# A change to a kernel

A Trainium2 kernel in Tile for eight cores. Each change is traced through the code before it is run; then its result is given, and at the end why.

## The inputs

From the reference program:

~~~python
kernel_name = 'mk_cond_resid_d4_seqx_r2_b9a6c9'
~~~

The reference program's inputs, by name, type and shape, before any split over the cores:

~~~text
x: bfloat16 [128, 128, 2048]
cond_128: bfloat16 [128, 128]
fside_S_0: bfloat16 [128]
L0_cond_weight: bfloat16 [128, 32, 9]
L0_cond_c_weight: bfloat16 [128, 128]
L1_cond_W0: bfloat16 [128, 128]
L1_cond_b0: bfloat16 [128]
L1_cond_W1: bfloat16 [128, 128]
L1_cond_b1: bfloat16 [128]
L1_cond_W2: bfloat16 [128, 8]
L1_cond_b2: bfloat16 [8]
L1_cond_weight: bfloat16 [8, 128, 128, 1]
L1_cond_bias_k: bfloat16 [8, 128]
L2_cond_W0: bfloat16 [128, 128]
L2_cond_b0: bfloat16 [128]
L2_cond_W1: bfloat16 [128, 128]
L2_cond_b1: bfloat16 [128]
L2_cond_W2: bfloat16 [128, 8]
L2_cond_b2: bfloat16 [8]
L2_cond_weight: bfloat16 [8, 128, 128, 1]
L2_cond_bias_k: bfloat16 [8, 128]
L3_cond_weight: bfloat16 [128, 32, 9]
L3_cond_c_weight: bfloat16 [128, 128]
~~~

## The kernel

This version passes the check below.

~~~python
from contextlib import ExitStack
from concourse import bass, mybir
from concourse.libnrt import ArmIdentity, get_dma_mask_from_physical
from concourse.masks import make_identity
NB = 18
NSLOT = 4
NRING = 9
NARMS = 128
L = 2048
H = L // 4
BF = mybir.dt.bfloat16
F32 = mybir.dt.float32
ACTF = mybir.ActivationFunctionType
ALU = mybir.AluOpType
AX = mybir.AxisListType
ET = mybir.EngineType
def input_shard_spec():
    return {}
def _routes():
    arms = [ArmIdentity(k, n=NARMS) for k in range(NARMS)]
    return {a.logical: a for a in arms}
def kernel(tc, ins, outs):
    nc = tc.nc
    out = outs[0]
    x = ins["x"]
    with ExitStack() as es:
        pool = es.enter_context(tc.tile_pool(name="keep", bufs=1))
        pbig = es.enter_context(tc.tile_pool(name="pbig", bufs=6, space=bass.MemoryType.PSUM))
        psml = es.enter_context(tc.tile_pool(name="psml", bufs=2, space=bass.MemoryType.PSUM))
        def ps_small(shape, dt, name):
            return psml.tile(shape, dt, name=name, tag="psml")
        def pbig_tile(name, shape=(128, H), dt=F32):
            return pbig.tile(list(shape), dt, name=name, tag="pbig")
        def sb(name, shape, dt=BF, tag=None):
            return pool.tile(shape, dt, name=name, tag=tag or name)
        def pair(name, shape, dt=BF):
            return [sb(f"{name}{i}", shape, dt) for i in range(2)]
        rbuf = sb("rbuf", [128, NSLOT, 7, L])
        o_ring = [sb(f"o{i}", [128, L]) for i in range(NRING)]
        xn = pair("xn", [128, L])
        X_t = pair("X", [128, 4, 514])
        P_t = pair("P", [128, 4, 514])
        y_t = pair("y", [128, 4, H])
        acc_t = pair("acc", [128, 128], F32)
        acc_odd = sb("acc_odd", [128, 128], F32)
        m0_t = pair("m0", [128, 128])
        m1_t = pair("m1", [128, 128])
        MT_t = pair("MT", [128, 128])
        bm_t = pair("bm", [128, 4], F32)
        ident = sb("ident", [128, 128])
        cond = sb("cond", [128, 128])
        W0 = pair("W0", [128, 128])
        W1 = pair("W1", [128, 128])
        W2 = sb("W2", [128, 2, 8])
        brow = sb("brow", [1, 5, 128])
        b2row = sb("b2row", [1, 2, 8])
        bk = sb("bk", [8, 2, 128])
        wn = pair("wn", [128, 32, 9])
        wp = pair("wp", [128, 16, 32])
        cw = pair("cw", [128, 128])
        wk = pair("wk", [128, 8, 128])
        w2T = sb("w2T", [128, 8, 128])
        Wt = pair("Wt", [128, 12, 128])
        onesb = sb("onesb", [1, 128])
        warm = sb("warm", [1, 8], F32)
        S = sb("S", [128, 4, 32])
        G = sb("G", [128, 4], F32)
        condT = sb("condT", [128, NB])
        bias = sb("bias", [128, 2, NB], F32)
        ex = sb("ex", [128, 2, NB, 8], F32)
        att = sb("att", [128, 2, NB, 8], F32)
        rs = sb("rs", [128, 2, NB], F32)
        bkT = sb("bkT", [128, 2, 8], F32)
        bv = sb("bv", [128, 2, NB], F32)
        b1v = sb("b1v", [128, NB])
        b2rep = sb("b2rep", [128, 4, NB], F32)
        dg = o_ring[NRING - 1][:].rearrange("p (i k c) -> p i k c", i=2, k=8)
        zeros = o_ring[0]
        ident_sq = ident[:, 0:128]
        def load_x(r, p):
            b = p * 2 + r if r < 2 else p * 16 + (r - 2)
            nc.sync.dma_start(out=xn[r % 2][:], in_=x[bass.ds(b, 1), :, :].rearrange("o c l -> (o c) l"))
        def load_wk(i):
            nc.sync.dma_start(
                out=wk[i][:],
                in_=ins[f"L{i + 1}_cond_weight"][:, :, :, :].rearrange("k o i u -> o k (i u)"),
            )
        phys = _routes()
        es.enter_context(tc.manual_schedule())
        nc.vector.memset(zeros[:, 0:128], 0.0)
        nc.scalar.dma_start(out=cond[:], in_=ins["cond_128"][:, :])
        nc.scalar.activation(warm[:], zeros[0:1, 0:8], ACTF.Gelu)
        nc.sync.dma_start(out=wn[0][:], in_=ins["L0_cond_weight"][:, :, :])
        pid_sp = nc.sync.partition_id()
        for i in (0, 1):
            nc.scalar.dma_start(out=W0[i][:], in_=ins[f"L{i + 1}_cond_W0"][:, :])
        for i in (0, 1):
            nc.sync.dma_start(out=W1[i][:], in_=ins[f"L{i + 1}_cond_W1"][:, :])
        for i in (0, 1):
            nc.sync.dma_start(out=W2[:, i, :], in_=ins[f"L{i + 1}_cond_W2"][:, :])
        load_x(0, pid_sp)
        for i, ln in ((0, "L0"), (1, "L3")):
            nc.sync.dma_start(out=cw[i][:], in_=ins[f"{ln}_cond_c_weight"][:, :])
        load_wk(0)
        load_wk(1)
        load_x(1, pid_sp)
        for i in (0, 1):
            nc.gpsimd.dma_start(out=brow[:, i, :], in_=ins[f"L{i + 1}_cond_b0"][:].unsqueeze(0))
        make_identity(nc, ident_sq)
        for i in (0, 1):
            nc.gpsimd.dma_start(out=brow[:, 2 + i, :], in_=ins[f"L{i + 1}_cond_b1"][:].unsqueeze(0))
        for i in (0, 1):
            nc.gpsimd.dma_start(out=b2row[:, i, :], in_=ins[f"L{i + 1}_cond_b2"][:].unsqueeze(0))
        nc.gpsimd.dma_start(out=brow[:, 4, :], in_=ins["fside_S_0"][:].unsqueeze(0))
        for i in (0, 1):
            nc.gpsimd.dma_start(out=bk[:, i, :], in_=ins[f"L{i + 1}_cond_bias_k"][:, :])
        nc.gpsimd.dma_start(out=wn[1][:], in_=ins["L3_cond_weight"][:, :, :])
        pid_v = nc.vector.partition_id()
        nc.vector.memset(onesb[:], 1.0)
        for w in wp:
            nc.vector.memset(w[:, 0:3, :], 0.0)
            nc.vector.memset(w[:, 12:16, :], 0.0)
        for P in X_t + P_t:
            nc.vector.memset(P[:, :, 0:1], 0.0)
            nc.vector.memset(P[:, :, 513:514], 0.0)
        nc.vector.memset(G[:], 0.0)
        for g in range(4):
            nc.vector.memset(G[32 * g : 32 * g + 32, g : g + 1], 1.0)
        def warm_pe(n):
            pz = ps_small([128, 128], F32, "pz")
            for _ in range(n):
                nc.tensor.matmul(pz[:], lhsT=zeros[:, 0:128], rhs=zeros[:, 0:128], start=True, stop=True)
        def evac(eng, o, i, b=None):
            if eng == "A":
                if b is None:
                    nc.scalar.copy(o, i)
                else:
                    nc.scalar.activation(o, i, ACTF.Identity, bias=b)
            elif b is None:
                nc.vector.tensor_copy(o, i)
            else:
                nc.vector.tensor_scalar(o, i, b, None, op0=ALU.add)
        def wp_fill(i, eng):
            eng.tensor_copy(wp[i][:, 3:12, :], wn[i][:].rearrange("p c t -> p t c"))
            eng.tensor_tensor(wp[i][:, 7, :], wp[i][:, 7, :], S[:, 0, :], op=ALU.add)
        def conv_weights(i, engs):
            for a in range(0, 12, 4):
                pw = pbig_tile("pw", (128, 4, 128), BF)
                for b in range(4):
                    nc.tensor.transpose(
                        pw[:, b, :],
                        wp[i][:, a + b : a + b + 4, :].rearrange("p t c -> p (t c)"),
                        ident_sq,
                    )
                evac(engs[a // 4], Wt[i][:, a : a + 4, :], pw[:])
        cwT = sb("cwT", [128, 2, 128], tag="wn0")
        def conv_bias_in():
            pc = ps_small([128, 2, 128], BF, "pc")
            for i in (0, 1):
                nc.tensor.transpose(pc[:, i, :], cw[i][:], ident_sq)
            nc.vector.tensor_copy(cwT[:], pc[:])
        def conv_bias():
            pb = ps_small([128, 2, NB], F32, "pb")
            for i in (0, 1):
                nc.tensor.matmul(pb[:, i, :], lhsT=cwT[:, i, :], rhs=condT[:], start=True, stop=False)
                nc.tensor.matmul(
                    pb[:, i, :], lhsT=brow[:, 4, :], rhs=onesb[:, 0:NB], start=False, stop=True
                )
            nc.vector.tensor_copy(bias[:], pb[:])
        def mlp(W, rhs, rows, h):
            ph = ps_small([128, 2, NB], F32, "ph")
            for i in (0, 1):
                nc.tensor.matmul(ph[:, i, :], lhsT=W[i][:], rhs=rhs(i), start=True, stop=False)
                nc.tensor.matmul(
                    ph[:, i, :], lhsT=brow[:, rows + i, :], rhs=onesb[:, 0:NB], start=False, stop=True
                )
            nc.scalar.activation(h[:], ph[:], ACTF.Gelu)
        def logits():
            lg = ps_small([128, 2, NB + 1, 8], F32, "lg")
            for i in (0, 1):
                for r in range(NB):
                    nc.tensor.matmul(
                        lg[:, i, r, :],
                        lhsT=h2[:, i, r : r + 1].broadcast_to([128, 128]),
                        rhs=W2[:, i, :],
                        start=True,
                        stop=True,
                    )
            return lg
        def logits_bias(lg):
            for i in (0, 1):
                nc.tensor.matmul(lg[:, i, NB, :], lhsT=onesb[:], rhs=b2row[:, i, :], start=True, stop=True)
        def shifted_logits(lg):
            mx = sb("mx", [128, 2, NB], F32)
            d = sb("d", [128, 2, NB, 8], F32)
            bb = sb("bb", [128, 2, 8], F32)
            nc.vector.tensor_copy(bb[:], lg[:, :, NB, :])
            nc.vector.tensor_tensor(
                d[:], lg[:, :, 0:NB, :], bb[:].unsqueeze(2).broadcast_to([128, 2, NB, 8]), op=ALU.add
            )
            nc.vector.tensor_reduce(mx[:], d[:], axis=AX.X, op=ALU.max)
            nc.vector.tensor_tensor(
                d[:], d[:], mx[:].unsqueeze(3).broadcast_to([128, 2, NB, 8]), op=ALU.subtract
            )
            return d
        def normalise():
            sm = sb("mx", [128, 2, NB], F32)
            nc.vector.tensor_reduce(sm[:], ex[:], axis=AX.X, op=ALU.add)
            nc.vector.reciprocal(rs[:], sm[:])
        def attention():
            nc.vector.tensor_tensor(
                att[:], ex[:], rs[:].unsqueeze(3).broadcast_to([128, 2, NB, 8]), op=ALU.mult
            )
        def mix_bias():
            pr = sb("pr", [128, 2, NB, 8], F32, tag="d")
            nc.vector.tensor_tensor(
                pr[:], att[:], bkT[:].unsqueeze(2).broadcast_to([128, 2, NB, 8]), op=ALU.mult
            )
            nc.vector.tensor_reduce(bv[:], pr[:], axis=AX.X, op=ALU.add)
            nc.vector.tensor_copy(b1v[:], bv[:, 0, :])
            gb = sb("gb", [128, 4, NB])
            nc.vector.tensor_tensor(
                gb[:],
                G[:].unsqueeze(2).broadcast_to([128, 4, NB]),
                bv[:, 1, :].unsqueeze(1).broadcast_to([128, 4, NB]),
                op=ALU.mult,
            )
            return gb
        def mix_bias_mm(gb):
            p4 = ps_small([128, 4, NB], F32, "p4")
            nc.tensor.matmul(p4[:], lhsT=S[:].rearrange("p a b -> p (a b)"), rhs=gb[:], start=True, stop=True)
            nc.vector.tensor_copy(b2rep[:], p4[:])
        def mats_mm(r):
            m0, m1, MT, bm = m0_t[r % 2], m1_t[r % 2], MT_t[r % 2], bm_t[r % 2]
            pm = ps_small([128, 132], F32, "pm")
            nc.tensor.matmul(pm[:, 0:128], lhsT=m0[:, 0:128], rhs=m1[:], start=True, stop=True)
            for g in range(4):
                for j in range(4):
                    nc.tensor.matmul(
                        pm[32 * j : 32 * j + 32, 128 + g : 129 + g],
                        lhsT=m1[:, 32 * g : 32 * g + 32],
                        rhs=b1v[:, r : r + 1],
                        start=True,
                        stop=True,
                    )
            nc.scalar.copy(MT[:], pm[:, 0:128])
            nc.vector.tensor_tensor(bm[:], pm[:, 128:132], b2rep[:, :, r], op=ALU.add)
        def stt_ops(r):
            ops = []
            for k in range(8):
                for i, w in ((0, wk[0]), (1, w2T)):
                    m = (m0_t, m1_t)[i][r % 2][:, 0:128]
                    acc = acc_t[i]
                    def op(i=i, k=k, w=w, m=m, acc=acc):
                        nc.vector.scalar_tensor_tensor(
                            m if k == 7 else acc[:],
                            w[:, k, :],
                            att[:, i, r, k : k + 1],
                            ident_sq if k == 0 else acc[:],
                            op0=ALU.mult,
                            op1=ALU.add,
                        )
                    ops.append(op)
            return ops
        queue = []
        def pop(n):
            for _ in range(min(n, len(queue))):
                queue.pop(0)()
        def poly_g(r, g, eng):
            ps = pbig_tile("psx")
            xv = xn[r % 2][:].rearrange("p (m j) -> p j m", j=4)
            for j in range(4):
                nc.tensor.matmul(
                    ps[32 * j : 32 * j + 32, :],
                    lhsT=ident[:, 32 * g : 32 * g + 32],
                    rhs=xv[:, j, :],
                    start=True,
                    stop=True,
                )
            evac(eng, X_t[r % 2][:, g, 1:513], ps[:])
        def conv_jp(i, r, jp, eng, lo=0, hi=H):
            src = (X_t, P_t)[i][r % 2]
            if i == 0:
                dst = y_t[r % 2][:, jp, lo:hi]
            else:
                dst = o_ring[r % NRING][:].rearrange("p (m j) -> p m j", j=4)[:, lo:hi, jp]
            ps = pbig_tile("psc")
            for s in range(3):
                for g in range(4):
                    nc.tensor.matmul(
                        ps[32 * g : 32 * g + 32, 0 : hi - lo],
                        lhsT=Wt[i][:, 4 * s - jp + 3, 32 * g : 32 * g + 32],
                        rhs=src[:, g, s + lo : s + hi],
                        start=s == 0,
                        stop=s == 2,
                    )
            evac(eng, dst, ps[:, 0 : hi - lo], bias[:, i, r : r + 1])
        def mix_g(r, g, eng, lo=0, hi=H):
            y, MT, bm = y_t[r % 2], MT_t[r % 2], bm_t[r % 2]
            ps = pbig_tile("psm")
            for j in range(4):
                nc.tensor.matmul(
                    ps[32 * j : 32 * j + 32, 0 : hi - lo],
                    lhsT=MT[:, 32 * g : 32 * g + 32],
                    rhs=y[:, j, lo:hi],
                    start=True,
                    stop=True,
                )
            evac(eng, P_t[r % 2][:, g, 1 + lo : 1 + hi], ps[:, 0 : hi - lo], bm[:, g : g + 1])
        def body(r, hi):
            for g in range(4):
                mix_g(r, g, "ADAA"[g])
                if g == 1:
                    pop(4)
            if r + 1 < hi:
                for jp in range(4):
                    conv_jp(0, r + 1, jp, "ADAA"[jp])
                    if jp == 1:
                        pop(4)
            if r + 2 < hi:
                for g in range(4):
                    poly_g(r + 2, g, "ADAA"[g])
                    if g == 1:
                        pop(4)
                if r + 4 < hi:
                    load_x(r + 4, pid)
            for jp in range(4):
                conv_jp(1, r, jp, "ADAA"[jp])
                if jp == 1:
                    pop(16)
                    if r + 1 < hi:
                        mats_mm(r + 1)
            if r + 2 < hi:
                queue.extend(stt_ops(r + 2))
        warm_pe(21)
        for g in range(4):
            q = slice(32 * g, 32 * g + 32)
            nc.vector.tensor_copy(S[q, :, :], ident[q, q].unsqueeze(1).broadcast_to([32, 4, 32]))
        wp_fill(0, nc.vector)
        pt = ps_small([128, 128], BF, "pt")
        nc.tensor.transpose(pt[:], cond[:], ident_sq)
        nc.vector.tensor_copy(condT[:, 0:2], pt[:, bass.ds(pid_v * 2, 2)])
        nc.vector.tensor_copy(condT[:, 2:NB], pt[:, bass.ds(pid_v * 16, 16)])
        warm_pe(3)
        h1 = sb("h1", [128, 2, NB])
        h2 = sb("h2", [128, 2, NB])
        conv_weights(0, "DDD")
        mlp(W0, lambda i: condT[:], 0, h1)
        warm_pe(8)
        mlp(W1, lambda i: h1[:, i, :], 2, h2)
        nc.scalar.activation(warm[:], onesb[:, 0:8], ACTF.Exp)
        lg = logits()
        warm_pe(4)
        poly_g(0, 0, "D")
        poly_g(0, 1, "A")
        logits_bias(lg)
        poly_g(0, 2, "A")
        poly_g(0, 3, "A")
        d0 = shifted_logits(lg)
        nc.scalar.activation(ex[:], d0[:], ACTF.Exp)
        conv_bias_in()
        halves = [(i, k) for i in (0, 1) for k in range(8)]
        def diag(sel, eng):
            for i, k in sel:
                e = ex[:, i, 0, k : k + 1]
                if eng == "A":
                    nc.scalar.activation(dg[:, i, k, :], ident_sq, ACTF.Copy, scale=e)
                else:
                    v = nc.vector if eng == "D" else nc.gpsimd
                    v.tensor_scalar(dg[:, i, k, :], ident_sq, e, None, op0=ALU.mult)
        diag(halves[13:16], "P")
        conv_bias()
        diag(halves[0:10], "D")
        diag(halves[10:13], "A")
        pid = nc.partition_id()
        wp_fill(1, nc.gpsimd)
        warm_pe(8)
        conv_jp(0, 0, 0, "A")
        normalise()
        tmp = o_ring[NRING - 2][:, 0:1024].rearrange("p (k c) -> p k c", k=8)
        nc.gpsimd.tensor_tensor(
            tmp, wk[0][:], ex[:, 0, 1, :].unsqueeze(2).broadcast_to([128, 8, 128]), op=ALU.mult
        )
        nc.gpsimd.tensor_tensor(tmp[:, 0:4], tmp[:, 0:4], tmp[:, 4:8], op=ALU.add)
        nc.gpsimd.tensor_tensor(tmp[:, 0:2], tmp[:, 0:2], tmp[:, 2:4], op=ALU.add)
        nc.gpsimd.tensor_tensor(acc_t[0][:], tmp[:, 0], tmp[:, 1], op=ALU.add)
        attention()
        pa = ps_small([128, 256], F32, "pa")
        for k in range(8):
            nc.tensor.matmul(pa[:, 0:128], lhsT=dg[:, 0, k, :], rhs=wk[0][:, k, :], start=k == 0, stop=k == 7)
        conv_jp(0, 0, 1, "A")
        for k in range(8):
            nc.tensor.matmul(pa[:, 128:256], lhsT=wk[1][:, k, :], rhs=dg[:, 1, k, :], start=k == 0, stop=k == 7)
        conv_jp(0, 0, 2, "A")
        for i, m in ((0, m0_t[0]), (1, m1_t[0])):
            nc.vector.scalar_tensor_tensor(
                m[:, 0:128],
                pa[:, 128 * i : 128 * i + 128],
                rs[:, i, 0:1],
                ident_sq,
                op0=ALU.mult,
                op1=ALU.add,
            )
        pk = ps_small([128, 2, 8], BF, "pk")
        for i in (0, 1):
            nc.tensor.transpose(pk[:, i, :], bk[:, i, :], ident[0:8, 0:8])
        nc.vector.tensor_copy(bkT[:], pk[:])
        gb0 = mix_bias()
        conv_jp(0, 0, 3, "A")
        mix_bias_mm(gb0)
        mats_mm(0)
        conv_weights(1, "DDD")
        mid, edge = H // 2, H // 2 + 16
        for g in range(4):
            mix_g(0, g, "ADAD"[g], 0, edge)
        for g in range(4):
            mix_g(0, g, "ADAD"[g], edge, H)
        for jp in range(4):
            conv_jp(1, 0, jp, "ADAD"[jp], 0, mid)
        for a in (0, 4):
            pw = pbig_tile("pw2", (128, 4, 128), BF)
            for b in range(4):
                nc.tensor.transpose(pw[:, b, :], wk[1][:, a + b, :], ident_sq)
            evac("AD"[a // 4], w2T[:, a : a + 4, :], pw[:])
        for jp in range(4):
            conv_jp(1, 0, jp, "ADAD"[jp], mid, H)
        load_x(2, pid)
        for g in range(4):
            poly_g(1, g, "ADAA"[g])
        nc.vector.scalar_tensor_tensor(
            m0_t[1][:, 0:128], acc_t[0][:], rs[:, 0, 1:2], ident_sq, op0=ALU.mult, op1=ALU.add
        )
        for k in range(8):
            acc = (acc_t[1], acc_odd)[k % 2]
            a1 = att[:, 1, 1, k : k + 1]
            if k == 1:
                nc.vector.tensor_scalar(acc[:], w2T[:, k, :], a1, None, op0=ALU.mult)
            else:
                nc.vector.scalar_tensor_tensor(
                    acc[:], w2T[:, k, :], a1, ident_sq if k == 0 else acc[:], op0=ALU.mult, op1=ALU.add
                )
        nc.vector.tensor_tensor(m1_t[1][:, 0:128], acc_t[1][:], acc_odd[:], op=ALU.add)
        queue.extend(stt_ops(2))
        for jp in range(4):
            conv_jp(0, 1, jp, "AAAA"[jp])
        mats_mm(1)
        for g in range(4):
            mix_g(1, g, "ADAD"[g])
        poly_g(2, 0, "A")
        for jp in range(4):
            conv_jp(1, 1, jp, "ADAD"[jp])
        for g in range(1, 4):
            poly_g(2, g, "A")
        pop(16)
        for jp in range(4):
            conv_jp(0, 2, jp, "AAAD"[jp])
        mats_mm(2)
        queue.extend(stt_ops(3))
        nsem = 7 * NSLOT + NSLOT + 1 + 7
        with tc.collective(replica_groups=[list(range(8))], shared_outs=[rbuf[:]], sems=nsem) as cc:
            recv = [cc.sems[7 * k : 7 * k + 7] for k in range(NSLOT)]
            credit = cc.sems[7 * NSLOT : 8 * NSLOT]
            done = cc.sems[8 * NSLOT]
            early = cc.sems[8 * NSLOT + 1 :]
            cols = [slice(0, L // 2), slice(L // 2, L)]
            def parts(r):
                if r == 0:
                    return [(cols[0], early), (cols[1], recv[0])]
                return [(slice(0, L), recv[r % NSLOT])]
            def exchange(lo, hi):
                for arm in tc.SwitchCoreId(engines=[ET.Pool, ET.SP], n=NARMS):
                    rank = arm.logical % 8
                    base = arm.logical - rank
                    root = phys[base]
                    if rank != 0:
                        mask = get_dma_mask_from_physical(int(arm), int(root))
                        for r in range(lo, hi):
                            s = r % NSLOT
                            if r >= NSLOT:
                                cc.wait_inc(credit[s], 1, block_collective=True)
                            for c, sems in parts(r):
                                cc.remote_dma(
                                    rbuf[:, s, rank - 1, c],
                                    o_ring[r % NRING][:, c],
                                    remote_sem=sems[rank - 1],
                                    pid=root.pa.pnc,
                                    routing_id=root.pa.rid,
                                    dma_engine_mask=mask,
                                )
                        continue
                    peers = [phys[base + p] for p in range(1, 8)]
                    incs = [bin(get_dma_mask_from_physical(int(q), int(arm))).count("1") for q in peers]
                    sent = 0
                    for r in range(lo, hi):
                        s = r % NSLOT
                        for c, sems in parts(r):
                            if r < 2:
                                nc.sync.dma_start(out=out[r, :, c], in_=o_ring[r][:, c])
                            for p in range(1, 8):
                                b = 2 * p + r if r < 2 else 16 * p + r - 2
                                cc.wait_inc(sems[p - 1], incs[p - 1], acquire=[rbuf[:, s, p - 1, c]])
                                nc.sync.dma_start(out=out[b, :, c], in_=rbuf[:, s, p - 1, c])
                        if r + NSLOT < NB:
                            for p, q in enumerate(peers):
                                m = get_dma_mask_from_physical(int(arm), int(q))
                                cc.remote_sem_update(
                                    credit[s],
                                    pid=q.pa.pnc,
                                    routing_id=q.pa.rid,
                                    dma_engine_mask=m & -m,
                                    release=[rbuf[:, s, p, :]],
                                    local_sem=done,
                                )
                                sent += 1
                    if sent:
                        cc.wait_inc(done, sent, block_collective=True)
            cut = NRING
            with tc.If(pid > 0):
                load_x(3, pid)
                load_x(4, pid)
                for g in range(4):
                    poly_g(3, g, "ADAD"[g])
                load_x(5, pid)
                for r in range(2, cut):
                    body(r, NB)
            exchange(0, cut)
            with tc.If(pid > 0):
                for r in range(cut, NB):
                    body(r, NB)
            exchange(cut, NB)
~~~

## The check

Each version is built for the chip and then run in the instruction-level simulator with its race detector on. The run must end, and the outputs must be finite and agree with the reference within bounds. A version can fail by a data race, a semaphore race, a deadlock, NaN or inf, wrong values, a read of memory that it has not written, or a refusal by the build. The simulator fills memory that was never written with NaN and refuses most reads of bytes that still belong to an earlier tile. Tile gives a tile its slot at its first write; tiles of one tag take their slots in the order in which the code first writes them, while other ready work may be reordered; a deadlock over slots is found when the kernel is built. The race detector takes semaphore waits and drains, with what follows from them, as order. Queue order serves between TensorE's matmuls and transposes, except in the row-tile case below; on another engine it does not order a compute instruction's write after an earlier compute instruction's read, whatever the distance. It also counts as data races, when nothing orders them, two engines on one PSUM bank and 32-partition quadrant, reads included; two matmuls from different row tiles of one tiling mode into one bank and quadrant; and two Pool instructions in which different Q7 cores both read or both write the same 16 partitions, the cores being counted from each operand's start partition. A wait on an engine's compute instruction covers its earlier compute instructions. Most reads of SBUF or PSUM bytes last written under another tensor's name are refused, padding included.

## Change 1, to the kernel above

~~~diff
--- before.py
+++ after.py
@@ -54,24 +54,25 @@
         W2 = sb("W2", [128, 2, 8])
         brow = sb("brow", [1, 5, 128])
         b2row = sb("b2row", [1, 2, 8])
-        bk = sb("bk", [8, 2, 128])
+        bk = sb("bk", [16, 2, 128])
         wn = pair("wn", [128, 32, 9])
         wp = pair("wp", [128, 16, 32])
         cw = pair("cw", [128, 128])
         wk = pair("wk", [128, 8, 128])
         w2T = sb("w2T", [128, 8, 128])
         Wt = pair("Wt", [128, 12, 128])
-        onesb = sb("onesb", [1, 128])
+        onesb = sb("onesb", [16, 128])
         warm = sb("warm", [1, 8], F32)
         S = sb("S", [128, 4, 32])
         G = sb("G", [128, 4], F32)
         condT = sb("condT", [128, NB])
         bias = sb("bias", [128, 2, NB], F32)
-        ex = sb("ex", [128, 2, NB, 8], F32)
+        ex = sb("ex", [128, 2, 2, 8], F32)
         att = sb("att", [128, 2, NB, 8], F32)
-        rs = sb("rs", [128, 2, NB], F32)
+        rs = sb("rs", [128, 2, 2], F32)
         bkT = sb("bkT", [128, 2, 8], F32)
-        bv = sb("bv", [128, 2, NB], F32)
+        NR = NB - 2
+        bv = sb("bv", [128, 2, 2], F32)
         b1v = sb("b1v", [128, NB])
         b2rep = sb("b2rep", [128, 4, NB], F32)
         dg = o_ring[NRING - 1][:].rearrange("p (i k c) -> p i k c", i=2, k=8)
@@ -88,6 +89,7 @@
         phys = _routes()
         es.enter_context(tc.manual_schedule())
         nc.vector.memset(zeros[:, 0:128], 0.0)
+        nc.vector.memset(bk[:], 0.0)
         nc.scalar.dma_start(out=cond[:], in_=ins["cond_128"][:, :])
         nc.scalar.activation(warm[:], zeros[0:1, 0:8], ACTF.Gelu)
         nc.sync.dma_start(out=wn[0][:], in_=ins["L0_cond_weight"][:, :, :])
@@ -113,7 +115,7 @@
             nc.gpsimd.dma_start(out=b2row[:, i, :], in_=ins[f"L{i + 1}_cond_b2"][:].unsqueeze(0))
         nc.gpsimd.dma_start(out=brow[:, 4, :], in_=ins["fside_S_0"][:].unsqueeze(0))
         for i in (0, 1):
-            nc.gpsimd.dma_start(out=bk[:, i, :], in_=ins[f"L{i + 1}_cond_bias_k"][:, :])
+            nc.gpsimd.dma_start(out=bk[8 * i : 8 * i + 8, i, :], in_=ins[f"L{i + 1}_cond_bias_k"][:, :])
         nc.gpsimd.dma_start(out=wn[1][:], in_=ins["L3_cond_weight"][:, :, :])
         pid_v = nc.vector.partition_id()
         nc.vector.memset(onesb[:], 1.0)
@@ -164,7 +166,7 @@
             for i in (0, 1):
                 nc.tensor.matmul(pb[:, i, :], lhsT=cwT[:, i, :], rhs=condT[:], start=True, stop=False)
                 nc.tensor.matmul(
-                    pb[:, i, :], lhsT=brow[:, 4, :], rhs=onesb[:, 0:NB], start=False, stop=True
+                    pb[:, i, :], lhsT=brow[:, 4, :], rhs=onesb[0:1, 0:NB], start=False, stop=True
                 )
             nc.vector.tensor_copy(bias[:], pb[:])
         def mlp(W, rhs, rows, h):
@@ -172,64 +174,99 @@
             for i in (0, 1):
                 nc.tensor.matmul(ph[:, i, :], lhsT=W[i][:], rhs=rhs(i), start=True, stop=False)
                 nc.tensor.matmul(
-                    ph[:, i, :], lhsT=brow[:, rows + i, :], rhs=onesb[:, 0:NB], start=False, stop=True
+                    ph[:, i, :], lhsT=brow[:, rows + i, :], rhs=onesb[0:1, 0:NB], start=False, stop=True
                 )
             nc.scalar.activation(h[:], ph[:], ACTF.Gelu)
-        def logits():
-            lg = ps_small([128, 2, NB + 1, 8], F32, "lg")
-            for i in (0, 1):
-                for r in range(NB):
-                    nc.tensor.matmul(
-                        lg[:, i, r, :],
-                        lhsT=h2[:, i, r : r + 1].broadcast_to([128, 128]),
-                        rhs=W2[:, i, :],
-                        start=True,
-                        stop=True,
-                    )
-            return lg
-        def logits_bias(lg):
-            for i in (0, 1):
-                nc.tensor.matmul(lg[:, i, NB, :], lhsT=onesb[:], rhs=b2row[:, i, :], start=True, stop=True)
-        def shifted_logits(lg):
-            mx = sb("mx", [128, 2, NB], F32)
-            d = sb("d", [128, 2, NB, 8], F32)
+        def softmax_first(lg):
+            v = lg[:, 0:48].rearrange("p (i r k) -> p i r k", i=2, r=3)
+            mx = sb("mx", [128, 2, 2], F32)
+            d = sb("d", [128, 2, 2, 8], F32)
             bb = sb("bb", [128, 2, 8], F32)
-            nc.vector.tensor_copy(bb[:], lg[:, :, NB, :])
+            nc.vector.tensor_copy(bb[:], v[:, :, 2, :])
             nc.vector.tensor_tensor(
-                d[:], lg[:, :, 0:NB, :], bb[:].unsqueeze(2).broadcast_to([128, 2, NB, 8]), op=ALU.add
+                d[:], v[:, :, 0:2, :], bb[:].unsqueeze(2).broadcast_to([128, 2, 2, 8]), op=ALU.add
             )
             nc.vector.tensor_reduce(mx[:], d[:], axis=AX.X, op=ALU.max)
             nc.vector.tensor_tensor(
-                d[:], d[:], mx[:].unsqueeze(3).broadcast_to([128, 2, NB, 8]), op=ALU.subtract
-            )
-            return d
-        def normalise():
-            sm = sb("mx", [128, 2, NB], F32)
-            nc.vector.tensor_reduce(sm[:], ex[:], axis=AX.X, op=ALU.add)
+                d[:], d[:], mx[:].unsqueeze(3).broadcast_to([128, 2, 2, 8]), op=ALU.subtract
+            )
+            nc.scalar.activation(ex[:, :, 0:2, :], d[:], ACTF.Exp)
+        def normalise_first():
+            sm = sb("sm", [128, 2, 2], F32, tag="mx")
+            nc.vector.tensor_reduce(sm[:], ex[:, :, 0:2, :], axis=AX.X, op=ALU.add)
             nc.vector.reciprocal(rs[:], sm[:])
-        def attention():
             nc.vector.tensor_tensor(
-                att[:], ex[:], rs[:].unsqueeze(3).broadcast_to([128, 2, NB, 8]), op=ALU.mult
-            )
-        def mix_bias():
-            pr = sb("pr", [128, 2, NB, 8], F32, tag="d")
+                att[:, :, 0:2, :],
+                ex[:, :, 0:2, :],
+                rs[:].unsqueeze(3).broadcast_to([128, 2, 2, 8]),
+                op=ALU.mult,
+            )
+        def mix_bias_first():
+            pr = sb("pr", [128, 2, 2, 8], F32, tag="d")
             nc.vector.tensor_tensor(
-                pr[:], att[:], bkT[:].unsqueeze(2).broadcast_to([128, 2, NB, 8]), op=ALU.mult
-            )
-            nc.vector.tensor_reduce(bv[:], pr[:], axis=AX.X, op=ALU.add)
-            nc.vector.tensor_copy(b1v[:], bv[:, 0, :])
-            gb = sb("gb", [128, 4, NB])
+                pr[:],
+                att[:, :, 0:2, :],
+                bkT[:].unsqueeze(2).broadcast_to([128, 2, 2, 8]),
+                op=ALU.mult,
+            )
+            nc.vector.tensor_reduce(bv[:, :, 0:2], pr[:], axis=AX.X, op=ALU.add)
+            return mix_bias_rows(bv[:], 0, 2)
+        def mix_bias_rows(src, r0, n):
+            nc.vector.tensor_copy(b1v[:, r0 : r0 + n], src[:, 0, :])
+            gb = sb(f"gb{r0}", [128, 4, n])
             nc.vector.tensor_tensor(
                 gb[:],
-                G[:].unsqueeze(2).broadcast_to([128, 4, NB]),
-                bv[:, 1, :].unsqueeze(1).broadcast_to([128, 4, NB]),
+                G[:].unsqueeze(2).broadcast_to([128, 4, n]),
+                src[:, 1, :].unsqueeze(1).broadcast_to([128, 4, n]),
                 op=ALU.mult,
             )
             return gb
-        def mix_bias_mm(gb):
-            p4 = ps_small([128, 4, NB], F32, "p4")
+        def mix_bias_mm(gb, r0, n):
+            p4 = ps_small([128, 4, n], F32, "p4")
             nc.tensor.matmul(p4[:], lhsT=S[:].rearrange("p a b -> p (a b)"), rhs=gb[:], start=True, stop=True)
-            nc.vector.tensor_copy(b2rep[:], p4[:])
+            nc.vector.tensor_copy(b2rep[:, :, r0 : r0 + n], p4[:])
+        def logits_rest(lg):
+            for i in (0, 1):
+                o = lg[0:NR, 48 + 8 * i : 56 + 8 * i]
+                nc.tensor.matmul(o, lhsT=h2[:, i, 2:NB], rhs=W2[:, i, :], start=True, stop=False)
+                nc.tensor.matmul(o, lhsT=onesb[0:1, 0:NR], rhs=b2row[:, i, :], start=False, stop=True)
+        aT = sb("aT", [NR, 2, 8])
+        def softmax_rest(lg):
+            v = lg[0:NR, 48:64].rearrange("p (i k) -> p i k", i=2)
+            mx = sb("mxr", [NR, 2], F32)
+            d = sb("dr", [NR, 2, 8], F32)
+            nc.vector.tensor_reduce(mx[:], v, axis=AX.X, op=ALU.max)
+            nc.vector.tensor_tensor(d[:], v, mx[:].unsqueeze(2).broadcast_to([NR, 2, 8]), op=ALU.subtract)
+            nc.scalar.activation(d[:], d[:], ACTF.Exp)
+            return d
+        def normalise_rest(d):
+            sm = sb("smr", [NR, 2], F32, tag="mxr")
+            nc.vector.tensor_reduce(sm[:], d[:], axis=AX.X, op=ALU.add)
+            rc = sb("rcr", [NR, 2], F32)
+            nc.vector.reciprocal(rc[:], sm[:])
+            nc.vector.tensor_tensor(aT[:], d[:], rc[:].unsqueeze(2).broadcast_to([NR, 2, 8]), op=ALU.mult)
+            big = sb("big", [NR, 2, NR, 8])
+            nc.vector.tensor_tensor(
+                big[:],
+                aT[:].unsqueeze(2).broadcast_to([NR, 2, NR, 8]),
+                ident[0:NR, 0:NR].unsqueeze(1).unsqueeze(3).broadcast_to([NR, 2, NR, 8]),
+                op=ALU.mult,
+            )
+            return big
+        def spread_rest(big):
+            prep = ps_small([128, 2, NR, 8], F32, "prep")
+            nc.tensor.matmul(prep[:], lhsT=onesb[0:NR, :], rhs=big[:], start=True, stop=True)
+            nc.vector.tensor_copy(att[:, :, 2:NB, :], prep[:])
+            pat = ps_small([16, NR], BF, "pat")
+            nc.tensor.transpose(pat[:], aT[:].rearrange("p i k -> p (i k)"), ident[0:NR, 0:NR])
+            atT = sb("atT", [16, NR])
+            nc.vector.tensor_copy(atT[:], pat[:])
+            return atT
+        def mix_bias_rest(atT):
+            pbv = ps_small([128, 2, NR], F32, "pbv")
+            for i in (0, 1):
+                nc.tensor.matmul(pbv[:, i, :], lhsT=bk[:, i, :], rhs=atT[:], start=True, stop=True)
+            return mix_bias_rows(pbv[:], 2, NR)
         def mats_mm(r):
             m0, m1, MT, bm = m0_t[r % 2], m1_t[r % 2], MT_t[r % 2], bm_t[r % 2]
             pm = ps_small([128, 132], F32, "pm")
@@ -278,7 +315,7 @@
                     stop=True,
                 )
             evac(eng, X_t[r % 2][:, g, 1:513], ps[:])
-        def conv_jp(i, r, jp, eng, lo=0, hi=H):
+        def conv_jp(i, r, jp, eng, lo=0, hi=H, between=None):
             src = (X_t, P_t)[i][r % 2]
             if i == 0:
                 dst = y_t[r % 2][:, jp, lo:hi]
@@ -294,6 +331,8 @@
                         start=s == 0,
                         stop=s == 2,
                     )
+            if between is not None:
+                between()
             evac(eng, dst, ps[:, 0 : hi - lo], bias[:, i, r : r + 1])
         def mix_g(r, g, eng, lo=0, hi=H):
             y, MT, bm = y_t[r % 2], MT_t[r % 2], bm_t[r % 2]
@@ -307,29 +346,36 @@
                     stop=True,
                 )
             evac(eng, P_t[r % 2][:, g, 1 + lo : 1 + hi], ps[:, 0 : hi - lo], bm[:, g : g + 1])
-        def body(r, hi):
+        def body(r, hi, lead=False):
+            def out_conv():
+                for jp in range(4):
+                    conv_jp(1, r, jp, "ADAA"[jp])
+                    if jp == 1 and r + 1 < hi and not lead:
+                        pop(16)
+                        mats_mm(r + 1)
             for g in range(4):
                 mix_g(r, g, "ADAA"[g])
                 if g == 1:
                     pop(4)
+            if lead:
+                out_conv()
             if r + 1 < hi:
                 for jp in range(4):
                     conv_jp(0, r + 1, jp, "ADAA"[jp])
                     if jp == 1:
-                        pop(4)
+                        pop(5)
             if r + 2 < hi:
                 for g in range(4):
                     poly_g(r + 2, g, "ADAA"[g])
                     if g == 1:
-                        pop(4)
+                        pop(16)
                 if r + 4 < hi:
                     load_x(r + 4, pid)
-            for jp in range(4):
-                conv_jp(1, r, jp, "ADAA"[jp])
-                if jp == 1:
-                    pop(16)
-                    if r + 1 < hi:
-                        mats_mm(r + 1)
+            if lead:
+                pop(16)
+                mats_mm(r + 1)
+            else:
+                out_conv()
             if r + 2 < hi:
                 queue.extend(stt_ops(r + 2))
         warm_pe(21)
@@ -348,17 +394,29 @@
         mlp(W0, lambda i: condT[:], 0, h1)
         warm_pe(8)
         mlp(W1, lambda i: h1[:, i, :], 2, h2)
-        nc.scalar.activation(warm[:], onesb[:, 0:8], ACTF.Exp)
-        lg = logits()
-        warm_pe(4)
-        poly_g(0, 0, "D")
+        nc.scalar.activation(warm[:], onesb[0:1, 0:8], ACTF.Exp)
+        lg = ps_small([128, 64], F32, "lg")
+        first = lg[:, 0:48].rearrange("p (i r k) -> p i r k", i=2, r=3)
+        for i in (0, 1):
+            for r in (0, 1):
+                nc.tensor.matmul(
+                    first[:, i, r, :],
+                    lhsT=h2[:, i, r : r + 1].broadcast_to([128, 128]),
+                    rhs=W2[:, i, :],
+                    start=True,
+                    stop=True,
+                )
+        warm_pe(6)
+        poly_g(0, 0, "A")
         poly_g(0, 1, "A")
-        logits_bias(lg)
-        poly_g(0, 2, "A")
+        for i in (0, 1):
+            nc.tensor.matmul(first[:, i, 2, :], lhsT=onesb[0:1, :], rhs=b2row[:, i, :], start=True, stop=True)
+        softmax_first(lg)
+        poly_g(0, 2, "D")
         poly_g(0, 3, "A")
-        d0 = shifted_logits(lg)
-        nc.scalar.activation(ex[:], d0[:], ACTF.Exp)
         conv_bias_in()
+        logits_rest(lg)
+        dr = softmax_rest(lg)
         halves = [(i, k) for i in (0, 1) for k in range(8)]
         def diag(sel, eng):
             for i, k in sel:
@@ -369,14 +427,14 @@
                     v = nc.vector if eng == "D" else nc.gpsimd
                     v.tensor_scalar(dg[:, i, k, :], ident_sq, e, None, op0=ALU.mult)
         diag(halves[13:16], "P")
-        conv_bias()
-        diag(halves[0:10], "D")
+        diag(halves[0:8], "D")
         diag(halves[10:13], "A")
+        conv_jp(0, 0, 0, "A", between=conv_bias)
+        diag(halves[8:10], "D")
         pid = nc.partition_id()
         wp_fill(1, nc.gpsimd)
-        warm_pe(8)
-        conv_jp(0, 0, 0, "A")
-        normalise()
+        conv_jp(0, 0, 1, "A")
+        normalise_first()
         tmp = o_ring[NRING - 2][:, 0:1024].rearrange("p (k c) -> p k c", k=8)
         nc.gpsimd.tensor_tensor(
             tmp, wk[0][:], ex[:, 0, 1, :].unsqueeze(2).broadcast_to([128, 8, 128]), op=ALU.mult
@@ -384,14 +442,15 @@
         nc.gpsimd.tensor_tensor(tmp[:, 0:4], tmp[:, 0:4], tmp[:, 4:8], op=ALU.add)
         nc.gpsimd.tensor_tensor(tmp[:, 0:2], tmp[:, 0:2], tmp[:, 2:4], op=ALU.add)
         nc.gpsimd.tensor_tensor(acc_t[0][:], tmp[:, 0], tmp[:, 1], op=ALU.add)
-        attention()
         pa = ps_small([128, 256], F32, "pa")
         for k in range(8):
             nc.tensor.matmul(pa[:, 0:128], lhsT=dg[:, 0, k, :], rhs=wk[0][:, k, :], start=k == 0, stop=k == 7)
-        conv_jp(0, 0, 1, "A")
         for k in range(8):
             nc.tensor.matmul(pa[:, 128:256], lhsT=wk[1][:, k, :], rhs=dg[:, 1, k, :], start=k == 0, stop=k == 7)
-        conv_jp(0, 0, 2, "A")
+        pk = ps_small([128, 16], F32, "pk")
+        for i in (0, 1):
+            nc.tensor.matmul(pk[:], lhsT=bk[:, i, :], rhs=ident[0:16, 0:16], start=i == 0, stop=i == 1)
+        nc.vector.tensor_copy(bkT[:], pk[:].rearrange("p (i k) -> p i k", i=2))
         for i, m in ((0, m0_t[0]), (1, m1_t[0])):
             nc.vector.scalar_tensor_tensor(
                 m[:, 0:128],
@@ -401,14 +460,12 @@
                 op0=ALU.mult,
                 op1=ALU.add,
             )
-        pk = ps_small([128, 2, 8], BF, "pk")
-        for i in (0, 1):
-            nc.tensor.transpose(pk[:, i, :], bk[:, i, :], ident[0:8, 0:8])
-        nc.vector.tensor_copy(bkT[:], pk[:])
-        gb0 = mix_bias()
+        gb0 = mix_bias_first()
+        conv_jp(0, 0, 2, "A")
+        mix_bias_mm(gb0, 0, 2)
+        big = normalise_rest(dr)
+        mats_mm(0)
         conv_jp(0, 0, 3, "A")
-        mix_bias_mm(gb0)
-        mats_mm(0)
         conv_weights(1, "DDD")
         mid, edge = H // 2, H // 2 + 16
         for g in range(4):
@@ -422,11 +479,12 @@
             for b in range(4):
                 nc.tensor.transpose(pw[:, b, :], wk[1][:, a + b, :], ident_sq)
             evac("AD"[a // 4], w2T[:, a : a + 4, :], pw[:])
+        for g in range(4):
+            poly_g(1, g, "ADAD"[g])
         for jp in range(4):
             conv_jp(1, 0, jp, "ADAD"[jp], mid, H)
         load_x(2, pid)
-        for g in range(4):
-            poly_g(1, g, "ADAA"[g])
+        atT = spread_rest(big)
         nc.vector.scalar_tensor_tensor(
             m0_t[1][:, 0:128], acc_t[0][:], rs[:, 0, 1:2], ident_sq, op0=ALU.mult, op1=ALU.add
         )
@@ -440,21 +498,27 @@
                     acc[:], w2T[:, k, :], a1, ident_sq if k == 0 else acc[:], op0=ALU.mult, op1=ALU.add
                 )
         nc.vector.tensor_tensor(m1_t[1][:, 0:128], acc_t[1][:], acc_odd[:], op=ALU.add)
+        for jp in range(3):
+            conv_jp(0, 1, jp, "A")
+        mats_mm(1)
+        conv_jp(0, 1, 3, "A")
+        gb2 = mix_bias_rest(atT)
+        mix_bias_mm(gb2, 2, NR)
         queue.extend(stt_ops(2))
-        for jp in range(4):
-            conv_jp(0, 1, jp, "AAAA"[jp])
-        mats_mm(1)
         for g in range(4):
             mix_g(1, g, "ADAD"[g])
-        poly_g(2, 0, "A")
+        pop(6)
+        for g in range(4):
+            poly_g(2, g, "A")
         for jp in range(4):
             conv_jp(1, 1, jp, "ADAD"[jp])
-        for g in range(1, 4):
-            poly_g(2, g, "A")
-        pop(16)
+            if jp == 1:
+                pop(2)
+        pop(8)
         for jp in range(4):
             conv_jp(0, 2, jp, "AAAD"[jp])
-        mats_mm(2)
+            if jp == 2:
+                mats_mm(2)
         queue.extend(stt_ops(3))
         nsem = 7 * NSLOT + NSLOT + 1 + 7
         with tc.collective(replica_groups=[list(range(8))], shared_outs=[rbuf[:]], sems=nsem) as cc:
@@ -522,7 +586,7 @@
                     poly_g(3, g, "ADAD"[g])
                 load_x(5, pid)
                 for r in range(2, cut):
-                    body(r, NB)
+                    body(r, NB, lead=r == 2)
             exchange(0, cut)
             with tc.If(pid > 0):
                 for r in range(cut, NB):
~~~

### Trace

**Step 1. The hunks in order.**
- Declarations: `bk` and `onesb` grow to 16 partitions. `ex`, `rs`, `bv` shrink to two rows. `NR = 16`.
- Start: Vector memset of `bk`. The two `bk` DMAs now land on partitions 0-7 (i=0) and 8-15 (i=1).
- `onesb` uses become `onesb[0:1, ...]`.
- Softmax splits into "first" (rows 0, 1, broadcast over 128 partitions) and "rest" (rows 2..17, one row per partition). New tiles include `gb0`, `gb2`, `aT`, `mxr`, `smr` (tag mxr), `dr`, `rcr`, `big`, `atT`; PSUM `prep`, `pat`, `pbv`, all of tag psml.
- `conv_jp` gets `between`; `body` gets `lead` and pops 4, 5, 16.
- Prologue: `lg` becomes `[128, 64]`. `conv_bias`, `pk`, `mats_mm(0)`, `poly_g(1, ..)`, `poly_g(2, ..)` and the pops move.

**Step 2. `bk`.** Does every byte read have a writer? `nc.vector.memset(bk[:], 0.0)` covers all 16 partitions and both halves, before the DMAs in code order; Tile orders the overlapping writes. The i half holds data on partitions 8i..8i+7 and zeros elsewhere. Only DMAs start at partition 8; every matmul reads `bk[:, i, :]` from partition 0.

`pk[:]` accumulates `bk[:, i, :]` against `ident[0:16, 0:16]`: column c gets `bk[c, i, o]`. Columns 0-7 come from i=0 and 8-15 from i=1, with zeros added from the other half. The group is start at i=0, stop at i=1. The view `(i k)` gives the old `bkT`.

**Step 3. `lg` columns.** The first part writes `first[:, i, r, :]`: columns 24i+8r, so 0, 8, 24, 32, and the bias goes to 16 and 40. `softmax_first` reads rows 0, 1 and 2, all written. `logits_rest` writes `lg[0:16, 48:56]`, then `56:64`, each start/stop closed before the next opens. By the Trainium skill's PSUM page, `first_mm` clears the written-bits of the whole bank on the quadrant but not the data, so columns 48-55 survive the second start. K=128 and K=1 operands both begin at partition 0, hence no differing row tile position.

PE writes 48:64 while Vector might still read 0:48 of the same bank. Is that a collision? Tile serializes two engines in one bank of one tensor, and `softmax_first(lg)` stands before `logits_rest(lg)`, so the write waits.

**Step 4. psml slots (two).** Order of first writes: ph (second mlp), `lg`, pz of `warm_pe(6)`, then `pc`, while `lg` is still needed by `logits_rest`, which sits behind `pc` on PE. Can `pc` wait for `lg`? With strict rotation it would take `lg`'s slot and close a cycle. Tile allocates from a free pool: pz has finished after its six matmuls and has no later user, so its slot is free for `pc`. No cycle on that rule.

Next: `pb` comes after `softmax_rest`'s reads of `lg` and after the `cwT` copy of `pc`. Then `pa` and `pk` are live together, two slots; `p4` follows the stt reads of `pa` and the `bkT` copy. `pm`, `prep`, `pat`, `pm`, `pbv`, `p4`: at most two are live at once. `pbv` is read by both operations of `mix_bias_rows` before `p4` is written.

**Step 5. `between=conv_bias`.** The psc matmuls of `conv_jp(0, 0, 0)` issue, then the `pb` matmuls, then the Vector copy to `bias`, then the ScalarE evacuation reading `bias`. On Vector the copy follows `diag(halves[0:8])`, which needs `ex`, produced by the earlier ScalarE Exp. ScalarE's evacuation stands behind that Exp, the rest Exp and its own diags, none of which needs `bias`. All edges point back in code order. psc is pbig, psml is separate.

**Step 6. The first rows.** `ex[:, i, 0, k]`, `ex[:, 0, 1, :]`, `rs[:, i, 0:1]` and `rs[:, 0, 1:2]` are all inside two rows. `pr` (tag d) is first written after Exp has read `d`; `sm` (tag mx) after the subtract has read `mx`. `mix_bias_rows(bv[:], 0, 2)` fills `b1v[:, 0:2]`, and `mix_bias_mm(gb0, 0, 2)` fills `b2rep[:, :, 0:2]`. `mats_mm(0)` and `mats_mm(1)` read columns 0 and 1 only.

**Step 7. The other rows.** `softmax_rest` reads one PSUM input per Vector instruction; the other is SBUF. `big[p, i, r, k] = aT[p, i, k] * ident[p, r]`, three free dims as in the former softmax broadcasts. `prep = ones^T big` sums over 16 partitions: `prep[o, i, r, k] = aT[r, i, k]`; 256 fp32 columns, 1 KiB, one bank. `onesb[0:16, :]` was set by `nc.vector.memset(onesb[:], 1.0)`. The copy goes to `att[:, :, 2:18, :]`, so row r+2 matches `h2[:, i, 2:NB]`.

`pat` is a bf16 transpose of 16x16 with bf16 output, unit step and even length. `atT[8i+k, r]` times `bk[8i+k, i, o]` gives bias row r; the zero half cancels the other i. `mix_bias_rows(pbv[:], 2, NR)` fills `b1v[:, 2:18]`, and `mix_bias_mm(gb2, 2, NR)` fills `b2rep[:, :, 2:18]`.

Is bf16 in `aT` too coarse? It adds about 2^-9 relative to weights whose mixed matrices are stored in bf16 anyway. The printed bounds are absent, so a small risk remains.

**Step 8. The stt queue.** `queue.extend(stt_ops(2))` comes after `spread_rest`, after both `acc_t` readers for row 1 and after `mats_mm(0)` read `m_t[0]`. Pops 6 + 2 + 8 = 16, then `mats_mm(2)` at jp == 2. Row 2 is complete.

body(2, lead): 16 queued for row 3; pops 4, 5, then 7; `pop(16)` finds none; `mats_mm(3)`; push row 4. body(3): 4, 5, 7, then `mats_mm(4)` at jp == 1. body(16): no poly, so 4, 5, and the remaining 7 go at `pop(16)` before `mats_mm(17)`. body(17): queue empty, no mats. Writes to `m_t[(r+1) % 2]` in body r follow `mats_mm(r-1)`.

**Step 9. Moved convs and loads.** `poly_g(1)` reads `xn[1]` loaded early; its evacuation to `X_t[1]` precedes `conv_jp(0, 1)`. `load_x(2)` rewrites `xn[0]` after `poly_g(0)`. `poly_g(2)` writes `X_t[0]` after `conv_jp(0, 0)`. In lead, `conv_jp(1, 2)` follows all `mix_g(2)`, then `conv_jp(0, 3)` uses `X_t[1]` from `poly_g(3)`. `o_ring[2]` is written before `exchange(0, cut)` as before.

**Step 10. Engine rules and space.** No Pool compute was added. New Vector pairs start at partition 0. `ex` and `d` shrink by 1024 bytes each; the new SBUF tiles need under 1 KiB, so the total falls. Semaphores and the exchange are untouched.

**Step 11. Weighing.** No fault was found. The riskiest new access is `logits_rest(lg)`, issued after `pc` has taken a slot; the free-pool allocation, with pz finished, closes it. Lesser doubt lies in the bf16 attention weights. The forecast is a pass.

Verdict before the run: it passes the check (chance of passing: 85 in 100).

### Result

The version passed the check.

## Why change 1 passed

A near version read memory that it had not written, or went out of bounds:

~~~text
concourse.bass_interp.WorkerFailure: Worker process crashed during simulation: 1 (exit code 1), 2 (exit code 1), 3 (exit code 1), 4 (exit code 1), 5 (exit code 1), 6 (exit code 1), 7 (exit code 1), 8 (exit code 1)
Worker 1 raised RuntimeError: Attempt to read data for sbuf tensor bias_158 (id: 61) accessed memory that's uninitialized
(The other workers' errors are in this exception's `raised`, and on stderr.)
~~~

From that version to this one:

~~~diff
--- before.py
+++ after.py
@@ -90,4 +90,5 @@
         es.enter_context(tc.manual_schedule())
         nc.vector.memset(zeros[:, 0:128], 0.0)
+        nc.vector.memset(bk[:], 0.0)
         nc.scalar.dma_start(out=cond[:], in_=ins["cond_128"][:, :])
         nc.scalar.activation(warm[:], zeros[0:1, 0:8], ACTF.Gelu)
@@ -119,5 +120,4 @@
         pid_v = nc.vector.partition_id()
         nc.vector.memset(onesb[:], 1.0)
-        nc.vector.memset(bk[:], 0.0)
         for w in wp:
             nc.vector.memset(w[:, 0:3, :], 0.0)
@@ -316,5 +316,5 @@
                 )
             evac(eng, X_t[r % 2][:, g, 1:513], ps[:])
-        def conv_jp(i, r, jp, eng, lo=0, hi=H):
+        def conv_jp(i, r, jp, eng, lo=0, hi=H, between=None):
             src = (X_t, P_t)[i][r % 2]
             if i == 0:
@@ -332,4 +332,6 @@
                         stop=s == 2,
                     )
+            if between is not None:
+                between()
             evac(eng, dst, ps[:, 0 : hi - lo], bias[:, i, r : r + 1])
         def mix_g(r, g, eng, lo=0, hi=H):
@@ -428,6 +430,5 @@
         diag(halves[0:8], "D")
         diag(halves[10:13], "A")
-        conv_jp(0, 0, 0, "A")
-        conv_bias()
+        conv_jp(0, 0, 0, "A", between=conv_bias)
         diag(halves[8:10], "D")
         pid = nc.partition_id()
@@ -463,8 +464,8 @@
         conv_jp(0, 0, 2, "A")
         mix_bias_mm(gb0, 0, 2)
+        big = normalise_rest(dr)
         mats_mm(0)
         conv_jp(0, 0, 3, "A")
         conv_weights(1, "DDD")
-        big = normalise_rest(dr)
         mid, edge = H // 2, H // 2 + 16
         for g in range(4):
~~~

Before the change `conv_bias()` stood well ahead of `conv_jp(0, 0, 0, "A")`; the change runs it inside that call, through `between=conv_bias`. The evacuation inside `conv_jp` reads `bias[:, i, r : r + 1]`, and the only writer of `bias` is `nc.vector.tensor_copy(bias[:], pb[:])` in `conv_bias`. Tile takes its dependencies from the order in which the code traces accesses, so a read traced before any write has nothing to wait for.

The near version has `conv_jp(0, 0, 0, "A")` followed by `conv_bias()`. Its first evacuation therefore reads `bias` before the copy, and the message names exactly that tensor: `bias_158` "accessed memory that's uninitialized". The passing version calls `between()` after the psc matmuls and before `evac(...)`. The bias matmuls still issue behind the convolution, but the copy is now traced first and the ScalarE read waits for it.

This adds no cycle. The copy needs `pb`, whose inputs `cwT`, `condT`, `brow` and `onesb` all have writers earlier in the code. The ScalarE work ahead of the evacuation (the two softmax Exps and `diag(halves[10:13], "A")` among it) does not need `bias`.

The difference also moves the `bk` memset and `normalise_rest(dr)`. Neither touches `bias`. The memset's move mends a second fault that the run did not reach: in the near version `nc.vector.memset(bk[:], 0.0)` stands after the two DMAs into `bk`, so it would have zeroed the loaded values.

On a chip. No chip run of this version is shown, and a pass in the simulator leaves that open.

The trace in hindsight. The forecast was right. Step 5 decided it: it traced psc matmuls, then the `pb` matmuls, the Vector copy to `bias`, then the evacuation, which is the order that the near version broke. Step 2 likewise checked that the `bk` memset precedes the DMAs in code order, which the near version also had the wrong way round. The recounts hold: 6 + 2 + 8 = 16 pops, 16 - 4 - 5 = 7 left in the bodies, 256 fp32 columns of `prep` in 1 KiB, and 1024 bytes saved on each of `ex` and `d`.

The last step ranked the `pc` slot as the riskiest access, not `bias`. The pass settles that no slot deadlock arises there in the build, and that the bf16 `aT` weights stay within the check's bounds, which are not printed.

To carry over. When a producer is moved to run behind a consumer's matmuls, check that its write is still traced before the first instruction that reads the tile, here the evacuation that takes `bias`, and not merely near the call that holds that read.
